# A change to a kernel

A Trainium2 kernel in raw Bass. Each change is traced through the code before it is run; then its result is given, and at the end why.

## The inputs

From the reference program:

~~~python
kernel_name = 'mk_metaformer_d2_conv_nhwc128_3f5a04'
~~~

The reference program's inputs, by name, type and shape:

~~~text
x: float32 [32, 56, 56, 128]
L0_conv_rpb_table: float32 [169, 4]
L0_conv_w_qkv: float32 [384, 128]
L0_conv_w_proj: float32 [128, 128]
L0_conv_b_proj: float32 [128]
L0_ffn_router_w: float32 [128, 8]
L0_ffn_router_b: float32 [8]
L0_ffn_expert_w: float32 [8, 128, 128]
L0_ffn_expert_b: float32 [8, 128]
L1_conv_Wf: float32 [128, 260]
L1_conv_bf: float32 [260]
L1_conv_k0: float32 [3, 3, 1, 128]
L1_conv_k1: float32 [5, 5, 1, 128]
L1_conv_k2: float32 [7, 7, 1, 128]
L1_conv_Wh: float32 [128, 128]
L1_conv_bh: float32 [128]
L1_conv_gamma: float32 [128]
L1_conv_beta: float32 [128]
L1_conv_Wp: float32 [128, 128]
L1_conv_bp: float32 [128]
L1_ffn_W: float32 [128, 128]
L1_ffn_V: float32 [128, 128]
L1_ffn_gamma: float32 [128]
L1_ffn_beta: float32 [128]
~~~

## The kernel

This version passes the check below. Parts that the changes do not touch are left out, as marked.

~~~python
from contextlib import ExitStack
import concourse.bass as bass
from concourse import mybir
F32 = mybir.dt.float32
ALU = mybir.AluOpType
ACT = mybir.ActivationFunctionType
AX = mybir.AxisListType
P = 128
C = 128
IMG = 56
PIX = IMG * IMG
WS = 7
SHIFT = 3
WTOK = WS * WS
HEADS = 4
HD = C // HEADS
EXPERTS = 8
TAPS = (3, 5, 7)
BANK = 512
MANY = 1 << 20
class Step:
# ... lines 22 to 28 left out
    def val(self, scale=1, plus=0):
        return self.loop * (self.unroll * scale) + (self.off * scale + plus)
    def slot(self, n):
        assert self.unroll % n == 0
        return self.off % n
    def turn(self, n, scale=1, plus=0):
        return self.loop * (self.unroll // n * scale) + (self.off // n * scale + plus)
def run_steps(eng, count, unroll, step, ahead=3):
    rounds = (count - 1 - ahead) // unroll
    if rounds < 3:
        for n in range(count):
            step(Step(0, unroll, n), n, n - count)
        return
    for n in range(unroll):
        step(Step(0, unroll, n), n, n - count)
    with eng.Fori(1, rounds) as it:
        for u in range(unroll):
            step(Step(it, unroll, u), MANY, -MANY)
    for n in range(rounds * unroll, count):
        step(Step(0, unroll, n), n, n - count)
def hold(eng, sem, value, ticks):
    eng.wait_ge(sem, value)
    eng.sem_inc(ticks, 1)
class Stage:
    def __init__(self, nc, name):
        self.nc, self.name, self.ctx, self.used = nc, name, ExitStack(), []
    def sb(self, name, shape):
        return self.ctx.enter_context(self.nc.sbuf_tensor(f"{self.name}_{name}", shape, F32))
    def ps(self, name, shape):
        return self.ctx.enter_context(self.nc.psum_tensor(f"{self.name}_{name}", shape, F32))
    def sem(self, name):
        self.used.append(self.ctx.enter_context(self.nc.semaphore(f"{self.name}_{name}")))
        return self.used[-1]
    def sems(self, name, n):
        return [self.sem(f"{name}{i}") for i in range(n)]
# ... lines 64 to 72 left out
def dram(ap, offset, dims):
    return bass.AP(ap.tensor, offset, [list(d) for d in dims])
def row_to_all(ap, n, offset=0):
    return dram(ap, offset, [(0, P), (1, n)])
def attention_stage(nc, B, x_win, w_qkv_t, w_proj_t, b_proj, rpb_rev, shift_mask, ident, x1):
    N = B * 8
    PAIRS, W = 4, 8
    SCALE = float(HD) ** -0.5
    EPS = 1e-6
    U = 8
    S = Stage(nc, "att")
    with S.ctx:
        idn = S.sb("idn", [P, P])
# ... lines 86 to 92 left out
        xin = S.sb("xin", [P, 8, PAIRS, C])
        stat = S.sb("stat", [P, 4, PAIRS, 6])
        mv = S.sb("mv", [P, 4, PAIRS, 2])
        rstd = S.sb("rstd", [P, 4, PAIRS])
        xn = S.sb("xn", [P, 4, PAIRS, C])
# ... lines 98 to 102 left out
        pr = S.sb("pr", [P, PAIRS * HEADS, 64])
# ... lines 104 to 113 left out
        const_in = S.sem("const_in")
        ticks = S.sem("ticks")
# ... lines 116 to 120 left out
        x_in = S.sems("x_in", 8)
# ... lines 122 to 125 left out
        centred = S.sem("centred")
# ... lines 127 to 129 left out
        xT_out, q_out, k_out, v_out = (S.sem(f"{n}_out") for n in ("xT", "q", "k", "v"))
# ... lines 131 to 147 left out
        def _(sp):
# ... lines 149 to 162 left out
            def load(n):
                s = n.slot(8)
                for odd in range(2):
                    src = dram(x_win, n.val(W * WTOK * C, odd * WTOK * C),
                               [(C, WTOK), (2 * WTOK * C, PAIRS), (1, C)])
                    sp.dma_start(xin[odd * 64:odd * 64 + WTOK, s, :, :], src).then_inc(x_in[s], 16)
            def step(n, first, last):
                if first == 0:
                    for k in range(6):
                        load(n + k)
                if last < -6:
                    if first >= 2:
                        hold(sp, x1_ready, n.val(1, -1), ticks)
                    load(n + 6)
                hold(sp, x1_ready, n.val(1, 1), ticks)
                for pair in range(PAIRS):
                    for odd in range(2):
                        off = n.val(WS * IMG * C, (2 * pair + odd) * WS * C)
                        sp.dma_start(dram(x1, off, [(IMG * C, WS), (C, WS), (1, C)]),
                                     x1s[odd * 64:odd * 64 + WTOK, n.slot(2), pair, :]).then_inc(x1_out[n.slot(2)], 16)
# ... lines 183 to 210 left out
            def step(n, first, last):
                if first == 0:
                    norm(n)
                    norm(n + 1)
                if last < -2:
                    if first >= 2:
                        pool.wait_ge(xT_out, n.val(1, -1))
                        pool.sem_inc(ticks, 1)
                    norm(n + 2)
# ... lines 220 to 268 left out
        def _(dve):
# ... lines 270 to 273 left out
            dve.wait_ge(const_in, 80)
            dve.wait_ge(rel_in, 32)
            for kind in range(2):
                for h in range(HEADS):
                    dve.tensor_tensor(bias[:, kind, h, :].rearrange("p (q j) -> p q j", j=WTOK),
                                      mask[:, kind, :].rearrange("p (q j) -> p q j", j=WTOK),
                                      relb[:, h, :].unsqueeze(1).to_broadcast([P, PAIRS, WTOK]),
                                      ALU.add).then_inc(bias_built, 1)
            def layer_stats(n):
                a, s = n.slot(4), n.slot(8)
                dve.wait_ge(x_in[s], n.turn(8, 32, 32))
                for t in range(PAIRS):
                    dve.bn_stats(stat[:, a, t, :], xin[:, s, t, :]).then_inc(stats_part, 1)
# ... lines 287 to 290 left out
            def softmax_front(n, kind):
                dve.wait_ge(scored, n.val(1, 1))
                dve.tensor_tensor(sc[:].rearrange("p (q h) j -> p h q j", h=HEADS)[:, :, :, 0:WTOK],
                                  psc[:, :, 0:PAIRS * WTOK].rearrange("p h (q j) -> p h q j", j=WTOK),
                                  bias[:, kind, :, :].rearrange("p h (q j) -> p h q j", j=WTOK), ALU.add).then_inc(biased, 1)
                dve.wait_ge(biased, n.val(1, 1))
                dve.tensor_reduce(mx[:], sc[:, :, 0:WTOK], AX.X, ALU.max).then_inc(maxed, 1)
                dve.wait_ge(maxed, n.val(1, 1))
                dve.tensor_tensor(sc[:, :, 0:WTOK], sc[:, :, 0:WTOK],
                                  mx[:].unsqueeze(2).to_broadcast([P, HEADS * PAIRS, WTOK]),
                                  ALU.subtract).then_inc(shifted, 1)
            def softmax_back(n):
                dve.wait_ge(exped, n.val(1, 1))
                dve.tensor_reduce(sm[:], pr[:, :, 0:WTOK], AX.X, ALU.add).then_inc(summed, 1)
                dve.wait_ge(summed, n.val(1, 1))
                dve.reciprocal(rs[:], sm[:]).then_inc(inverted, 1)
                dve.wait_ge(inverted, n.val(1, 1))
                dve.tensor_tensor(pr[:, :, 0:WTOK], pr[:, :, 0:WTOK],
                                  rs[:].unsqueeze(2).to_broadcast([P, HEADS * PAIRS, WTOK]),
                                  ALU.mult).then_inc(probs, 1)
            def residual(n, first):
                dve.wait_ge(projected, n.val(1, 1))
                dve.wait_ge(bproj_added, n.val(1, 1))
                if first >= 2:
                    dve.wait_ge(x1_out[n.slot(2)], n.turn(2, 16 * W))
                dve.tensor_tensor(x1s[:, n.slot(2), :, :].rearrange("p q c -> p (q c)"), pb[:, 1, :],
                                  xin[:, n.slot(8), :, :].rearrange("p q c -> p (q c)"), ALU.add).then_inc(x1_ready, 1)
            dve.wait_ge(bias_built, 2 * HEADS)
            def step(n, first, last):
                kind = n.slot(8) == 7
                if first == 0:
                    for k in range(3):
                        layer_stats(n + k)
                softmax_front(n, int(kind))
                if last < -3:
                    if first >= 1:
                        dve.wait_ge(normed, n.val())
                        dve.sem_inc(ticks, 1)
                    layer_stats(n + 3)
                softmax_back(n)
                if first >= 1:
                    residual(n - 1, first - 1)
                if last == -1:
                    residual(n, first)
            run_steps(dve, N, U, step)
        @block.tensor
        def _(pe):
            pe.wait_ge(const_in, 80)
            pe.wait_ge(zeroed_v, 2)
            pe.wait_ge(zeroed_p, 11)
            def turn(n, first):
                pe.wait_ge(normed, n.val(1, 1))
                if first >= 1:
                    pe.wait_ge(k_out, n.val())
                for t in range(PAIRS):
                    ins = pe.transpose(pf[:, 0, t * P:(t + 1) * P], xn[:, n.slot(4), t, :], idn[:])
                ins.then_inc(f0_full, 1)
            def qk(n, first):
                pe.wait_ge(xT_out, n.val(1, 1))
# ... lines 350 to 373 left out
            def turn_probs(n, first):
# ... lines 375 to 377 left out
                for half in range(2):
                    if half == 1 and first >= 1:
                        hold(pe, x1_ready, n.val(), ticks)
                    for pair in range(PAIRS):
                        at = pair * HEADS + 2 * half
# ... lines 383 to 404 left out
            def step(n, first, last):
                if first == 0:
                    turn(n, 0)
                    qk(n, 0)
                    values(n)
                if last < -1:
                    turn(n + 1, 1)
# ... lines 412 to 424 left out
                    attend(n)
                    project(n)
            run_steps(pe, N, U, step)
def expert_stage(nc, B, x1, router_w, router_b, expert_w, expert_b, erank, ident, x2):
    T = 7
    GROUP = T * P
    N = B * PIX // GROUP
# ... lines 432 to 458 stand in the diff
        one = S.sb("one", [P, 2, T, E])
# ... lines 460 to 471 stand in the diff
        paired = S.sb("paired", [P, 2, 2, C])
        others = S.sb("others", [P, 2, C])
        px = S.ps("px", [P, 2, BANK])
        pr = S.ps("pr", [P, BANK])
        pe_out = S.ps("pe_out", [P, 2, 2, BANK])
# ... lines 477 to 525 stand in the diff
                    hold(pool, normed_act, n.val(1, -1), ticks)
                hold(pool, stats, n.val(1, 1), ticks)
                pool.tensor_scalar(rstd[:, a, :], mv[:, a, :, 1], EPS, None, ALU.add).then_inc(eps_added, 1)
                pool.wait_ge(eps_added, n.val(1, 1))
                pool.tensor_tensor(rstd[:, a, :], rstd[:, a, :], halfneg[:], ALU.pow).then_inc(rstd_done, 1)
            def norm(n, t):
# ... lines 532 to 538 stand in the diff
                hold(pool, scaled_ready, n.val(T, t + 1), ticks)
                pool.tensor_tensor(paired[:, b, :, :], scaled[:, b, 0:2, :], scaled[:, b, 2:4, :], ALU.add)\
                    .then_inc(paired_ready, 1)
            def join(n, t, first):
                b = (n.off * T + t) % 2
                if first >= 1 or t >= 2:
                    hold(pool, mixed, n.val(T, t - 1), ticks)
                pool.wait_ge(paired_ready, n.val(T, t + 1))
                pool.tensor_tensor(others[:, b, :], paired[:, b, 0, :], paired[:, b, 1, :], ALU.add)\
                    .then_inc(others_ready, 1)
            def step(n, first, last):
                if first == 0:
                    for k in range(2):
                        scale(n + k, k)
                        for t in range(TP):
                            norm(n + k, t)
                for t in range(T):
                    pair(n, t, first)
                    if 1 <= t <= TP and last < -2:
                        norm(n + 2, t - 1)
                    join(n, t, first)
                    if t == 0 and last < -2:
                        scale(n + 2, first + 2)
                        hold(pool, turned[1], n.val(1, 1), ticks)
            run_steps(pool, N, U, step, 4)
        @block.scalar
# ... lines 565 to 571 stand in the diff
            def norm(n):
# ... lines 573 to 593 stand in the diff
                    ins = act.activation(scaled[:, b, e, :], pe_out[:, b, 1, e * C:(e + 1) * C], ACT.Identity, scale=g)
# ... lines 595 to 624 stand in the diff
                a = n.slot(2)
                hold(dve, rstd_done, n.val(1, 1), ticks)
                dve.scalar_tensor_tensor(out=nmean[:, a, TP:T], in0=mv[:, a, TP:T, 0], scalar=-1.0, in1=rstd[:, a, TP:T],
                                         op0=ALU.mult, op1=ALU.mult).then_inc(nmean_done, 1)
            def layer_stats_end(n):
                a = n.slot(2)
                hold(dve, stats_part, n.val(T, T), ticks)
                for t in range(T):
                    ins = dve.bn_aggr(mv[:, a, t, :], stat[:, a, t, :])
                ins.then_inc(stats, 1)
            ranks = rank[:].unsqueeze(1).to_broadcast([P, T, E])
            def wide(x):
                return x.unsqueeze(2).to_broadcast([P, T, E])
# ... lines 638 to 675 stand in the diff
            def route_between(n, t, place, more):
# ... lines 677 to 709 stand in the diff
                route_between(n, t, 2, more)
                hold(dve, mixing, n.val(T * MIX, MIX * t + 1), ticks)
                gated(n, t, 3, odd[:, b, :])
                route_between(n, t, 3, more)
                if first >= 1 or t >= 1:
                    add_others(n, t - 1)
                route_between(n, t, 4, more)
                hold(dve, mixing, n.val(T * MIX, MIX * t + 2), ticks)
                gated(n, t, 2, acc[:, n.slot(3), t, :])
                route_between(n, t, 5, more)
            def tile_of(n, t):
                m, u = (n, t) if t >= 0 else (n - 1, T - 1)
                return acc[:, m.slot(3), u, :], (n.off * T + t) % 2
            def add_odd(n, t):
                a, b = tile_of(n, t)
                hold(dve, mixing, n.val(T * MIX, MIX * (t + 1)), ticks)
                dve.tensor_tensor(a, a, odd[:, b, :], ALU.add).then_inc(joined, 1)
            def add_others(n, t):
# ... lines 728 to 730 left out
                dve.tensor_tensor(a, a, others[:, b, :], ALU.add).then_inc(mixed, 1)
            def step(n, first, last):
                if first == 0:
                    for k in range(3):
                        if k >= 1:
                            negate(n + k - 1)
                        if k == 2:
                            hold(dve, normed, n.val(TP, TP), ticks)
                        layer_stats(n + k, 0, T)
# ... lines 740 to 746 stand in the diff
                    if last < -2 and t == 2:
                        negate(n + 2)
                    if last < -3 and t == 5:
                        hold(dve, normed, n.val(TP, 2 * TP), ticks)
# ... lines 751 to 759 stand in the diff
                    layer_stats_end(n + 3)
# ... lines 761 to 773 stand in the diff
            def logits(n, first):
                pe.wait_ge(xT_out[1], n.val(1, 1))
                if first >= 1:
                    pe.wait_ge(routing, n.val(ROUTE_OPS))
# ... lines 778 to 796 stand in the diff
                    hold(pe, mixing, n.val(T * 4, 4 * (t - 1)), ticks)
                    hold(pe, scaled_ready, n.val(T, t - 1), ticks)
                for half in range(2):
                    ins = pe.matmul(pe_out[:, b, half, :], xnT[:, n.slot(2), t, :],
                                    we[:, half * 4:half * 4 + 4, :].rearrange("d e c -> d (e c)"), start=True, stop=True)
                ins.then_inc(expert_done, 1)
            def step(n, first, last):
# ... lines 804 to 811 stand in the diff
                        if t == 0:
# ... lines 813 to 822 stand in the diff
GROUPS = C // QUAD
ODD = IMG // 2 + 1
EVEN = IMG // 2
BLOCKS = (2, 3, 5)
FURTHEST = (64, 128, 256)
G_LEN = tuple(P - 1 + P * b for b in BLOCKS)
G_OFF = (0, G_LEN[0], G_LEN[0] + G_LEN[1])
# ... lines 830 to 834 left out
def load_rolled(eng, dst, pitch, src, n, rows, sem):
    for half in range(2):
        for row, tile, tiles in rows[half]:
            for col, w0, ws in COLS:
                p0 = half * pitch + w0
                eng.dma_start(dst[p0:p0 + ws, tile:tile + tiles, :],
                              dram(src, n.val(PIX * C, (row * IMG + col) * C),
                                   [(C, ws), (2 * IMG * C, tiles), (1, C)])).then_inc(sem, 16)
def focal_input_stage(nc, B, x2, Wf, bf, edge_mask, ident, q, c0, gates):
    EPS = 1e-6
    OUT = 2 * C + 4
    CH = 4
    CHUNKS = [(t, min(CH, ODD - t)) for t in range(0, ODD, CH)]
    NCH = len(CHUNKS)
    assert CHUNKS[-1][1] == 1
    N = B * NCH
    U = 2 * NCH
    AHEAD = 4 + NCH
    S = Stage(nc, "foc")
    with S.ctx:
        idn = S.sb("idn", [P, P])
# ... lines 856 to 860 left out
        xin = S.sb("xin", [P, 2, ODD, C])
        stat = S.sb("stat", [P, CH, 6])
        mv = S.sb("mv", [P, 4, CH, 2])
        rstd = S.sb("rstd", [P, 4, CH])
        nmean = S.sb("nmean", [P, 4, CH])
        xn = S.sb("xn", [P, 2, 4, C])
# ... lines 867 to 870 left out
        px = S.ps("px", [P, 2, BANK])
        py = S.ps("py", [P, 2, 2, BANK])
        ticks = S.sem("ticks")
        const_in = S.sem("const_in")
        zeroed = S.sem("zeroed")
        filled = S.sem("filled")
        cbias_built = S.sem("cbias_built")
        x_in = S.sems("x_in", 2)
        stats_part, stats, eps_added, rstd_done = (S.sem(f"{k}") for k in ("stats_part", "stats", "eps_added", "rstd_done"))
        nmean_done = S.sem("nmean_done")
        normed, turned, xT_out = S.sem("normed"), S.sem("turned"), S.sem("xT_out")
        made, ctx_read, gates_read, q_read = S.sem("made"), S.sem("ctx_read"), S.sem("gates_read"), S.sem("q_read")
        q_biased = S.sem("q_biased")
        q_out, c_out, g_out = S.sems("q_out", 2), S.sems("c_out", 2), S.sems("g_out", 2)
# ... lines 885 to 887 left out
        def pairs(n):
            t0, tn = CHUNKS[n.off % NCH]
# ... lines 890 to 893 left out
        def _(sp):
            for dst, src in ((idn[:], ident), (wf[:], Wf), (bias[:], row_to_all(bf, OUT)), (edge[:], edge_mask)):
                sp.dma_start(dst, src).then_inc(const_in, 16)
# ... lines 897 to 927 left out
        def _(pool):
            for s in range(2):
                pool.memset(xin[:, s, :, :], 0.0).then_inc(zeroed, 1)
            pool.memset(halfneg[:], -0.5).then_inc(filled, 1)
            pool.wait_ge(filled, 1)
            pool.wait_ge(const_in, 64)
            def scale(n, first):
# ... lines 935 to 938 left out
                pool.tensor_scalar(rstd[:, a, 0:tn], mv[:, a, 0:tn, 1], EPS, None, ALU.add).then_inc(eps_added, 1)
                pool.wait_ge(eps_added, n.val(1, 1))
                pool.tensor_tensor(rstd[:, a, 0:tn], rstd[:, a, 0:tn], halfneg[:, 0:tn], ALU.pow).then_inc(rstd_done, 1)
            def add_bias(n):
                m, c = image(n)
                t0, tn = CHUNKS[c]
                hold(pool, q_read, n.val(2, 2), ticks)
                x = qs[:, m.slot(2), t0:t0 + tn, :]
                pool.tensor_tensor(x, x, bias[:, 0:C].unsqueeze(1).to_broadcast([P, tn, C]), ALU.add).then_inc(q_biased, 1)
            def step(n, first, last):
                if first == 0:
                    for k in range(4):
                        scale(n + k, k)
                if last < -4:
                    scale(n + 4, first + 4)
                add_bias(n)
            run_steps(pool, N, U, step, AHEAD)
        @block.scalar
        def _(act):
            act.wait_ge(const_in, 64)
            def normalise(n, first):
                m, c = image(n)
                t0, tn = CHUNKS[c]
                act.wait_ge(nmean_done, n.val(1, 1))
                if first >= 2:
                    act.sem_inc(ticks, 1)
# ... lines 965 to 969 left out
            def turned_out(n, first):
                tn = CHUNKS[n.off % NCH][1]
                act.wait_ge(turned, n.val(1, 1))
                if first >= 2:
                    act.sem_inc(ticks, 1)
                    act.wait_ge(made, n.val(2, -2))
                act.activation(xnT[:, n.slot(2), 0:tn * P], px[:, n.slot(2), 0:tn * P], ACT.Copy).then_inc(xT_out, 1)
            def step(n, first, last):
# ... lines 978 to 986 left out
                if c == 0 and first >= 2 * NCH:
                    act.wait_ge(q_out[m.slot(2)], m.turn(2, 32))
                    act.sem_inc(ticks, 1)
                for y, t, tn, up, value in pairs(n):
                    act.wait_ge(gates_read, value)
                    act.activation(qs[:, m.slot(2), t:t + tn, :], py[:, y, 0:tn, 0:C], ACT.Copy).then_inc(q_read, up)
            run_steps(act, N, U, step, AHEAD)
        @block.vector
        def _(dve):
            dve.wait_ge(const_in, 64)
            for k in range(4):
                dve.tensor_scalar(cbias[:, k, :], bias[:, C:2 * C], edge[:, k:k + 1], None, ALU.mult).then_inc(cbias_built, 1)
            dve.wait_ge(cbias_built, 4)
            def layer_stats(n):
                m, c = image(n)
                t0, tn = CHUNKS[c]
# ... lines 1003 to 1043 left out
        def _(pe):
            pe.wait_ge(const_in, 64)
            def turn(n, first):
                tn = CHUNKS[n.off % NCH][1]
                hold(pe, normed, n.val(1, 1), ticks)
                if first >= 2:
                    hold(pe, xT_out, n.val(1, -1), ticks)
                for t in range(tn):
                    ins = pe.transpose(px[:, n.slot(2), t * P:(t + 1) * P], xn[:, n.slot(2), t, :], idn[:])
                ins.then_inc(turned, 1)
            def step(n, first, last):
                if first == 0:
                    turn(n, 0)
                if last < -1:
                    turn(n + 1, first + 1)
                pe.wait_ge(xT_out, n.val(1, 1))
                t0, _ = CHUNKS[n.off % NCH]
                for y, t, tn, up, value in pairs(n):
                    if first >= 1:
                        hold(pe, gates_read, n.val(2, y - 1), ticks)
                        hold(pe, q_read, n.val(2, y - 1), ticks)
                    for j in range(tn):
                        at = (t + j - t0) * P
                        ins = pe.matmul(py[:, y, j, 0:OUT], xnT[:, n.slot(2), at:at + P], wf[:], start=True, stop=True)
                    ins.then_inc(made, up)
            run_steps(pe, N, U, step, AHEAD)
def convolution_stage(nc, B, c0, gates, kernels, gap_mask, ctx_all):
    N = C
    HALF = B // 2
    U = 8
# ... lines 1074 to 1077 left out
    S = Stage(nc, "conv")
    with S.ctx:
        gvec = S.sb("gvec", [C, G_ALL])
        ones = S.sb("ones", [P, P])
        gap = S.sb("gap", [P, 1])
        gate = S.sb("gate", [P, 4, B, EVEN])
# ... lines 1084 to 1100 left out
        ticks = S.sem("ticks")
        zeroed = S.sem("zeroed")
        taps_in, gvec_out = S.sem("taps_in"), S.sem("gvec_out")
        const_in = S.sem("const_in")
# ... lines 1105 to 1117 left out
        def _(sp):
            sp.wait_ge(zeroed, 1)
            for k, size in enumerate(TAPS):
                r = size // 2
                at = G_OFF[k] + P - 1 + FURTHEST[k] - r * ROW - r
# ... lines 1123 to 1139 left out
            def load(g):
                s = g.slot(2)
                sp.dma_start(cin[:, s, :, :, :].rearrange("p b j c -> p (b j c)"),
                             dram(c0, g.val(P * B * ODD * PER), [(B * ODD * PER, P), (1, B * ODD * PER)]))\
                  .then_inc(c0_in[s], 16)
                hold(sp, rows_made[s], g.turn(2, 48, 48), ticks)
                sp.dma_start(toep[:, s, :, :], dram(rows_dram, s * PER * P * T_ALL, [(T_ALL, P), (P * T_ALL, PER), (1, T_ALL)]))\
                  .then_inc(toep_in[s], 16)
# ... lines 1148 to 1174 left out
            def step(n, first, last):
                pool.wait_ge(activated[1], n.val(1, 1))
                if first >= 1:
                    pool.sem_inc(ticks, 1)
                    pool.wait_ge(combined, n.val())
                pool.tensor_tensor(g2[:], c2[:, n.slot(2), :, 2:2 + EVEN], gate[:, 1, :, :], ALU.mult).then_inc(gated2, 1)
            run_steps(pool, N, U, step, AHEAD)
        @block.scalar
        def _(act):
# ... lines 1184 to 1190 left out
            def gelu(k, n, first):
                dst, slots = (c1, c2, c3)[k], (4, 2, 2)[k]
# ... lines 1193 to 1269 left out
            def step(n, first, last):
                if first >= 1:
                    combine(n - 1, first - 1)
                if last < -1:
                    first_gate(n, first)
                    products(n, first)
            run_steps(dve, N + 1, U, step, AHEAD)
        @block.tensor
        def _(pe):
            pe.wait_ge(zeroed, 4)
            def convolve(k, n, first, group_first):
# ... lines 1281 to 1292 left out
                for blk in order:
# ... lines 1294 to 1297 left out
                    for half in range(2):
                        b = slice(half * HALF, (half + 1) * HALF)
                        if k == 0:
                            src = cch[:, n.slot(4), b, below:below + EVEN]
                        else:
                            src = (c1, c2)[k - 1][:, n.slot((4, 2)[k - 1]), b, below + i0:below + i1]
                        ins = pe.matmul(pc[k][:, half, 0:HALF * EVEN].rearrange("p (b i) -> p b i", i=EVEN)[:, :, i0:i1],
                                        w, src, start=(blk == order[0]), stop=(blk == order[-1]), skip_group_check=True)
# ... lines 1306 to 1312 left out
            def step(n, first, last):
                if first == 0:
                    convolve(0, n, 0, 0)
                    convolve(0, n + 1, 1, 0)
                    convolve(1, n, 0, 0)
                if last < -3:
                    convolve(0, n + 2, first + 2, 0)
                if first >= 1:
                    average(n - 1, first - 1)
                if last < -2:
                    convolve(1, n + 1, first + 1, 0)
                if last < -1:
                    convolve(2, n, first, 0)
            run_steps(pe, N + 1, U, step, AHEAD)
def focal_output_stage(nc, B, ctx_all, q, x2, Wh, bh, gamma, beta, Wp, bp, ident, x3, gram):
    TOK = 2 * IMG
    CH = 4
    NCH = EVEN // CH
    EPS, EPS_T = 1e-3, 1e-5
    N = B * NCH
    U = 2 * NCH
    AHEAD = 3 + NCH
    S = Stage(nc, "mod")
    with S.ctx:
        idn = S.sb("idn", [P, P])
# ... lines 1338 to 1349 left out
        xin = S.sb("xin", [TOK, 2, EVEN, C])
# ... lines 1351 to 1356 left out
        mv = S.sb("mv", [TOK, 2, 2, CH, 2])
# ... lines 1358 to 1365 left out
        ticks = S.sem("ticks")
        const_in, filled = S.sem("const_in"), S.sem("filled")
        scaled, beta_wide, bias_made, bias_built = (S.sem(k) for k in ("scaled", "beta_wide", "bias_made", "bias_built"))
        c_in, q_in, x_in = S.sems("c_in", 2), S.sems("q_in", 2), S.sems("x_in", 2)
        x_biased = S.sem("x_biased")
        turned, cT_out, modulated = S.sem("turned"), S.sem("cT_out"), S.sem("modulated")
        biased, gated = S.sem("biased"), S.sem("gated")
# ... lines 1373 to 1378 left out
        CONSTS = 16 * 7
# ... lines 1380 to 1444 left out
            def step(n, first, last):
                if first == 0:
                    for k in range(3):
                        rsqrt(n + k, 0, EPS, k)
                    add_bias(n)
                    rsqrt(n, 1, EPS_T, 0)
                    add_bias(n + 1)
                if last < -3:
                    rsqrt(n + 3, 0, EPS, first + 3)
                if last < -1:
                    rsqrt(n + 1, 1, EPS_T, first + 1)
                if last < -2:
                    add_bias(n + 2)
# ... lines 1458 to 1657 left out
def recurrent_stage(nc, B, x3, gram, W, w_t, v_t, gamma, beta, ident, out):
    TC = 16
    N = PIX // TC
    COLS_ = TC * B
    SUB = 4
    TT = TC // SUB
    ROWS = TT * B
    EPS, EPS_T = 1e-5, 1e-5
    COUNT = float(B * PIX)
    U = 4
    S = Stage(nc, "rec")
    with S.ctx:
        idn = S.sb("idn", [P, P])
# ... lines 1671 to 1684 left out
        xin = S.sb("xin", [ROWS, 4, SUB, C])
        stat = S.sb("stat", [ROWS, SUB, 6])
        mv = S.sb("mv", [ROWS, 2, SUB, 2])
        rstd = S.sb("rstd", [ROWS, 2, SUB])
        xn = S.sb("xn", [ROWS, 2, SUB, C])
# ... lines 1690 to 1697 left out
        ticks = S.sem("ticks")
        const_in, filled, setup = S.sem("const_in"), S.sem("filled"), S.sem("setup")
        setup_pe, setup_pool = S.sem("setup_pe"), S.sem("setup_pool")
        x_in = S.sems("x_in", 4)
        stats_part, stats, eps_added, rstd_done, normed = (S.sem(k) for k in ("stats_part", "stats", "eps_added", "rstd_done", "normed"))
        turned, xT_out = S.sem("turned"), S.sem("xT_out")
# ... lines 1704 to 1708 left out
        CONSTS = 16 * 7
# ... lines 1710 to 1717 left out
            def load(n):
                for sub in range(SUB):
                    move(x3, n, xin[:, n.slot(4), sub, :], sub, x_in[n.slot(4)])
            def step(n, first, last):
                if first == 0:
                    for k in range(3):
                        load(n + k)
                if last < -3:
                    if first >= 1:
                        hold(sp, res_made, n.val(), ticks)
                    load(n + 3)
                hold(sp, res_made, n.val(1, 1), ticks)
                for sub in range(SUB):
                    move(out, n, res[:, n.slot(2), sub, :], sub, stored[n.slot(2)])
# ... lines 1732 to 1755 left out
            def step(n, first, last):
                if first == 0:
                    norm(n)
                    norm(n + 1)
                if last < -2:
                    pool.wait_ge(turned, n.val(1, 1))
                    norm(n + 2)
# ... lines 1763 to 1765 left out
            def step(n, first, last):
                a = n.slot(2)
                for t in range(TC):
                    cs = slice(t * B, (t + 1) * B)
                    if t == 0 and first >= 2:
                        act.wait_ge(y_turned, n.val(1, -1))
                        act.sem_inc(ticks, 1)
                    act.wait_ge(added, n.val(TC, t + 1))
                    act.activation(yT[:, a, cs], ph[:, a, cs], ACT.Sigmoid).then_inc(moved, 1)
# ... lines 1775 to 1907 left out
    x1 = scratch("x1", B * PIX, C)
# ... lines 1909 to 1912 left out
    gates = scratch("gates", P, 4, B, EVEN)
# ... lines 1914 to 1941 left out
        "erank": np.tile(np.arange(EXPERTS, 0, -1).astype(np.float32), (P, 1)),
# ... lines 1943 to 1986 left out
~~~

## The check

Each version is built for the chip and then run in the instruction-level simulator with its race detector on. The run must end, and the outputs must be finite and agree with the reference within bounds. A version can fail by a data race, a semaphore race, a deadlock, NaN or inf, wrong values, a read of memory that it has not written, or a refusal by the build. The simulator fills memory that was never written with NaN and refuses most reads of bytes that still belong to an earlier tile.

## Change 1, to the kernel above

~~~diff
--- before.py
+++ after.py
@@ -432,27 +432,26 @@
     EPS = 1e-5
     E = EXPERTS
     NOT_CHOSEN = -1e38
-    ROUTE_OPS = 19
-    GAP_READY = 13
+    ROUTE_OPS = 15
+    GAP_READY = 8
     TP = 5
     U = 6
     S = Stage(nc, "moe")
     with S.ctx:
         idn = S.sb("idn", [P, P])
         wr = S.sb("wr", [C, E])
-        br = S.sb("br", [P, E])
+        wr_last = S.sb("wr_last", [C, E])
         we = S.sb("we", [C, E, C])
-        be = S.sb("be", [E, C])
+        we_last = S.sb("we_last", [C, E, C])
         rank = S.sb("rank", [P, E])
         halfneg = S.sb("halfneg", [P, T])
-        xin = S.sb("xin", [P, 3, T, C])
+        xin = S.sb("xin", [P, 6, T, C])
         stat = S.sb("stat", [P, 2, T, 6])
         mv = S.sb("mv", [P, 2, T, 2])
         rstd = S.sb("rstd", [P, 2, T])
         nmean = S.sb("nmean", [P, 2, T])
         xn = S.sb("xn", [P, 2, T, C])
         xnT = S.sb("xnT", [C, 2, T, P])
-        logit = S.sb("logit", [P, T, E])
         rest = S.sb("rest", [P, T, E])
         hit = S.sb("hit", [P, 2, T, E])
         ranked = S.sb("ranked", [P, 2, T, E])
@@ -460,12 +459,9 @@
         best = S.sb("best", [P, 2, T])
         top = S.sb("top", [P, 2, T])
         gap = S.sb("gap", [P, T])
-        second = S.sb("second", [P, T])
-        total = S.sb("total", [P, T])
         share = S.sb("share", [P, 2, T])
         part = S.sb("part", [P, 2, T, E])
         gate = S.sb("gate", [P, 2, T, E])
-        gateT = S.sb("gateT", [E, T, P])
         acc = S.sb("acc", [P, 3, T, C])
         odd = S.sb("odd", [P, 2, C])
         scaled = S.sb("scaled", [P, 2, 4, C])
@@ -477,49 +473,55 @@
         ticks = S.sem("ticks")
         const_in = S.sem("const_in")
         filled = S.sem("filled")
-        x_in = S.sems("x_in", 3)
+        centred = S.sem("centred")
+        x_in = S.sems("x_in", 6)
         stats_part, stats = S.sem("stats_part"), S.sem("stats")
         eps_added, rstd_done, normed = S.sem("eps_added"), S.sem("rstd_done"), S.sem("normed")
         nmean_done, normed_act = S.sem("nmean_done"), S.sem("normed_act")
         turned, xT_out = S.sems("turned", 2), S.sems("xT_out", 2)
         logits_made = S.sem("logits_made")
         routing = S.sem("routing")
-        second_ready = S.sem("second_ready")
-        gates_turned, gT_out = S.sems("gates_turned", 2), S.sems("gT_out", 2)
-        bias_made, acc_begun = S.sems("bias_made", 2), S.sems("acc_begun", 2)
+        shares_ready = S.sem("shares_ready")
         expert_done = S.sem("expert_done")
         mixing, joined, mixed = S.sem("mixing"), S.sem("joined"), S.sem("mixed")
         scaled_ready, paired_ready, others_ready = S.sem("scaled_ready"), S.sem("paired_ready"), S.sem("others_ready")
         x2_out = S.sems("x2_out", 3)
         block = S.block()
         HALVES = ((0, 4), (4, T))
+        MIX = 4
         CONSTS = 16 * 6
+        BIASES = 16 * 2
         @block.sync
         def _(sp):
-            for dst, src in ((idn[:], ident), (wr[:], router_w), (br[:], row_to_all(router_b, E)),
+            for dst, src in ((idn[:], ident), (wr[:], router_w), (wr_last[:], row_to_all(router_w, E, (C - 1) * E)),
                              (we[:], dram(expert_w, 0, [(C, C), (C * C, E), (1, C)])),
-                             (be[:], expert_b), (rank[:], erank)):
+                             (we_last[:], dram(expert_w, (C - 1) * C, [(0, C), (C * C, E), (1, C)])), (rank[:], erank)):
                 sp.dma_start(dst, src).then_inc(const_in, 16)
+            sp.wait_ge(centred, 2)
+            sp.dma_start(wr[C - 1:C, :], dram(router_b, 0, [(E, 1), (1, E)])).then_inc(const_in, 16)
+            sp.dma_start(we[C - 1:C, :, :], dram(expert_b, 0, [(E * C, 1), (C, E), (1, C)])).then_inc(const_in, 16)
             def load(n):
-                sp.dma_start(xin[:, n.slot(3), :, :], dram(x1, n.val(GROUP * C), [(T * C, P), (1, T * C)]))\
-                  .then_inc(x_in[n.slot(3)], 16)
-            def step(n, first, last):
-                if first == 0:
-                    for k in range(min(3, N)):
+                sp.dma_start(xin[:, n.slot(6), :, :], dram(x1, n.val(GROUP * C), [(T * C, P), (1, T * C)]))\
+                  .then_inc(x_in[n.slot(6)], 16)
+            def step(n, first, last):
+                if first == 0:
+                    for k in range(min(4, N)):
                         load(n + k)
-                if last < -3:
-                    hold(sp, acc_begun[1], n.val(1, 1), ticks)
-                    load(n + 3)
+                if last < -4:
+                    if first >= 2:
+                        hold(sp, mixing, n.val(T * MIX, -T * MIX), ticks)
+                    load(n + 4)
                 hold(sp, mixed, n.val(T, T), ticks)
                 sp.dma_start(dram(x2, n.val(GROUP * C), [(T * C, P), (1, T * C)]), acc[:, n.slot(3), :, :])\
                   .then_inc(x2_out[n.slot(3)], 16)
-            run_steps(sp, N, U, step, 4)
+            run_steps(sp, N, U, step, 5)
             for s in range(3):
                 sp.wait_ge(x2_out[s], 16 * ((N + 2 - s) // 3))
         @block.gpsimd
         def _(pool):
             pool.memset(halfneg[:], -0.5).then_inc(filled, 1)
-            pool.wait_ge(filled, 1)
+            pool.memset(xn[:], 1.0).then_inc(filled, 1)
+            pool.wait_ge(filled, 2)
             def scale(n, first):
                 a = n.slot(2)
                 if first >= 2:
@@ -532,7 +534,7 @@
                 a = n.slot(2)
                 if t == 0:
                     hold(pool, rstd_done, n.val(1, 1), ticks)
-                pool.tensor_scalar(xn[:, a, t, :], xin[:, n.slot(3), t, :], mv[:, a, t, 0:1],
+                pool.tensor_scalar(xn[:, a, t, 0:C - 1], xin[:, n.slot(6), t, 0:C - 1], mv[:, a, t, 0:1],
                                    rstd[:, a, t:t + 1], ALU.subtract, ALU.mult).then_inc(normed, 1)
             def pair(n, t, first):
                 b = (n.off * T + t) % 2
@@ -565,7 +567,8 @@
         def _(act):
             def front(n, first):
                 if first >= 1:
-                    act.wait_ge(mixed, n.val(T, -T))
+                    act.wait_ge(expert_done, n.val(T, -T))
+                    act.sem_inc(ticks, 1)
                 for b, (t0, t1) in enumerate(HALVES):
                     act.wait_ge(turned[b], n.val(1, 1))
                     act.activation(xnT[:, n.slot(2), t0:t1, :], px[:, b, 0:(t1 - t0) * P], ACT.Copy).then_inc(xT_out[b], 1)
@@ -573,21 +576,20 @@
                 a = n.slot(2)
                 hold(act, nmean_done, n.val(1, 1), ticks)
                 for t in range(TP, T):
-                    ins = act.activation(xn[:, a, t, :], xin[:, n.slot(3), t, :], ACT.Identity,
+                    ins = act.activation(xn[:, a, t, 0:C - 1], xin[:, n.slot(6), t, 0:C - 1], ACT.Identity,
                                          bias=nmean[:, a, t:t + 1], scale=rstd[:, a, t:t + 1])
                 ins.then_inc(normed_act, 1)
-            def second_weight(n):
+            def shares(n):
                 act.wait_ge(routing, n.val(ROUTE_OPS, GAP_READY))
-                act.activation(second[:], gap[:], ACT.Exp).then_inc(second_ready, 1)
-            def gates(n):
-                for b, (t0, t1) in enumerate(HALVES):
-                    act.wait_ge(gates_turned[b], n.val(1, 1))
-                    act.activation(gateT[:, t0:t1, :], px[0:E, b, 0:(t1 - t0) * P], ACT.Copy).then_inc(gT_out[b], 1)
+                act.activation(share[:, 0, :], gap[:], ACT.Sigmoid, scale=-1.0)
+                act.activation(share[:, 1, :], gap[:], ACT.Sigmoid).then_inc(shares_ready, 1)
             def pick(n, t, first):
                 b = (n.off * T + t) % 2
                 if first >= 1 or t >= 2:
                     act.wait_ge(paired_ready, n.val(T, t - 1))
                     act.sem_inc(ticks, 1)
+                if t == 0:
+                    hold(act, routing, n.val(ROUTE_OPS, ROUTE_OPS), ticks)
                 act.wait_ge(expert_done, n.val(T, t + 1))
                 for e in range(4):
                     g = gate[:, n.slot(2), t, 4 + e:5 + e]
@@ -595,30 +597,30 @@
                 ins.then_inc(scaled_ready, 1)
             def step(n, first, last):
                 if first == 0:
+                    act.wait_ge(filled, 2)
                     norm(n)
                     norm(n + 1)
                     front(n, 0)
-                    second_weight(n)
-                    gates(n)
+                    shares(n)
                 for t in range(T):
                     pick(n, t, first)
                     if last < -1:
                         if t == 0:
                             front(n + 1, first)
-                        if t == 3:
-                            second_weight(n + 1)
-                        if t == 5:
-                            gates(n + 1)
+                        if t == 2:
+                            shares(n + 1)
                     if t == 4 and last < -2:
                         norm(n + 2)
             run_steps(act, N, U, step, 4)
         @block.vector
         def _(dve):
             dve.wait_ge(const_in, CONSTS)
+            dve.tensor_tensor(wr[:], wr[:], wr_last[:], ALU.subtract).then_inc(centred, 1)
+            dve.tensor_tensor(we[:], we[:], we_last[:], ALU.subtract).then_inc(centred, 1)
             def layer_stats(n, t0, t1):
-                a, s = n.slot(2), n.slot(3)
+                a, s = n.slot(2), n.slot(6)
                 if t0 == 0:
-                    hold(dve, x_in[s], n.turn(3, 16, 16), ticks)
+                    hold(dve, x_in[s], n.turn(6, 16, 16), ticks)
                 for t in range(t0, t1):
                     dve.bn_stats(stat[:, a, t, :], xin[:, s, t, :]).then_inc(stats_part, 1)
             def negate(n):
@@ -638,38 +640,30 @@
             def route(n, k):
                 if k == 0:
                     dve.wait_ge(logits_made, n.val(1, 1))
-                    ins = dve.tensor_tensor(logit[:], pr[:, 0:T * E].rearrange("p (t e) -> p t e", e=E),
-                                            br[:].unsqueeze(1).to_broadcast([P, T, E]), ALU.add)
-                    ins.then_inc(routing, 1)
-                    return
-                if k == 13:
-                    hold(dve, second_ready, n.val(1, 1), ticks)
-                dve.wait_ge(routing, n.val(ROUTE_OPS, k))
-                i = 0 if k <= 6 else 1
-                x, at = (logit, rest)[i], (1, 7)[i]
-                if k == at:
-                    ins = dve.tensor_reduce(best[:, i, :], x[:], AX.X, ALU.max)
-                elif k == at + 1:
-                    ins = dve.tensor_tensor(hit[:, i, :, :], x[:], wide(best[:, i, :]), ALU.is_equal)
-                elif k == at + 2:
+                else:
+                    dve.wait_ge(routing, n.val(ROUTE_OPS, k))
+                if k == 12:
+                    hold(dve, shares_ready, n.val(1, 1), ticks)
+                logit = pr[:, 0:T * E].rearrange("p (t e) -> p t e", e=E)
+                i = 0 if k <= 5 else 1
+                x = (logit, rest[:])[i]
+                if k in (0, 6):
+                    ins = dve.tensor_reduce(best[:, i, :], x, AX.X, ALU.max)
+                elif k in (1, 8):
+                    ins = dve.tensor_tensor(hit[:, i, :, :], x, wide(best[:, i, :]), ALU.is_equal)
+                elif k in (2, 9):
                     ins = dve.tensor_tensor(ranked[:, i, :, :], hit[:, i, :, :], ranks, ALU.mult)
-                elif k == at + 3:
+                elif k in (3, 10):
                     ins = dve.tensor_reduce(top[:, i, :], ranked[:, i, :, :], AX.X, ALU.max)
-                elif k == at + 4:
+                elif k in (4, 11):
                     ins = dve.tensor_tensor(one[:, i, :, :], ranked[:, i, :, :], wide(top[:, i, :]), ALU.is_equal)
-                elif k == 6:
+                elif k == 5:
                     ins = dve.scalar_tensor_tensor(out=rest[:], in0=one[:, 0, :, :], scalar=NOT_CHOSEN,
-                                                   in1=logit[:], op0=ALU.mult, op1=ALU.add)
-                elif k == 12:
+                                                   in1=logit, op0=ALU.mult, op1=ALU.add)
+                elif k == 7:
                     ins = dve.tensor_tensor(gap[:], best[:, 1, :], best[:, 0, :], ALU.subtract)
-                elif k == 13:
-                    ins = dve.tensor_scalar(total[:], second[:], 1.0, None, ALU.add)
-                elif k == 14:
-                    ins = dve.reciprocal(share[:, 0, :], total[:])
-                elif k == 15:
-                    ins = dve.tensor_tensor(share[:, 1, :], share[:, 0, :], second[:], ALU.mult)
-                elif k in (16, 17):
-                    ins = dve.tensor_tensor(part[:, k - 16, :, :], one[:, k - 16, :, :], wide(share[:, k - 16, :]), ALU.mult)
+                elif k in (12, 13):
+                    ins = dve.tensor_tensor(part[:, k - 12, :, :], one[:, k - 12, :, :], wide(share[:, k - 12, :]), ALU.mult)
                 else:
                     ins = dve.tensor_tensor(gate[:, n.slot(2), :, :], part[:, 0, :, :], part[:, 1, :, :], ALU.add)
                 ins.then_inc(routing, 1)
@@ -677,33 +671,26 @@
                 k = 6 * (t - 1) + place - 4
                 if more and 0 <= k < ROUTE_OPS:
                     route(n + 1, k)
-            def begin(n, first):
-                if first >= 2:
-                    dve.wait_ge(x2_out[n.slot(3)], n.turn(3, 16))
-                for b, (t0, t1) in enumerate(HALVES):
-                    dve.wait_ge(bias_made[b], n.val(1, 1))
-                    dve.tensor_tensor(acc[:, n.slot(3), t0:t1, :],
-                                      px[:, b, 0:(t1 - t0) * C].rearrange("p (t c) -> p t c", c=C),
-                                      xin[:, n.slot(3), t0:t1, :], ALU.add).then_inc(acc_begun[b], 1)
-            MIX = 4
-            def gated(n, t, e, into, start=False):
+            def gated(n, t, e, into, start=False, onto=None):
                 g = gate[:, n.slot(2), t, e:e + 1]
                 src = pe_out[:, (n.off * T + t) % 2, 0, e * C:(e + 1) * C]
                 if start:
                     dve.tensor_scalar(into, src, g, None, ALU.mult).then_inc(mixing, 1)
                 else:
-                    dve.scalar_tensor_tensor(out=into, in0=src, scalar=g, in1=into, op0=ALU.mult, op1=ALU.add)\
+                    dve.scalar_tensor_tensor(out=into, in0=src, scalar=g, in1=into if onto is None else onto, op0=ALU.mult, op1=ALU.add)\
                        .then_inc(mixing, 1)
             def mix(n, t, first, more):
                 b = (n.off * T + t) % 2
                 if first >= 1 or t >= 2:
                     hold(dve, joined, n.val(T, t - 1), ticks)
+                if t == 0:
+                    hold(dve, routing, n.val(ROUTE_OPS, ROUTE_OPS), ticks)
                 dve.wait_ge(expert_done, n.val(T, t + 1))
                 gated(n, t, 1, odd[:, b, :], start=True)
                 route_between(n, t, 0, more)
-                if t == 0:
-                    hold(dve, acc_begun[1], n.val(1, 1), ticks)
-                gated(n, t, 0, acc[:, n.slot(3), t, :])
+                if t == 0 and first >= 3:
+                    hold(dve, x2_out[n.slot(3)], n.turn(3, 16), ticks)
+                gated(n, t, 0, acc[:, n.slot(3), t, :], onto=xin[:, n.slot(6), t, :])
                 route_between(n, t, 1, more)
                 if first >= 1 or t >= 1:
                     add_odd(n, t - 1)
@@ -740,7 +727,6 @@
                         layer_stats_end(n + k)
                     for k in range(ROUTE_OPS):
                         route(n, k)
-                    begin(n, 0)
                 more = last < -1
                 for t in range(T):
                     mix(n, t, first, more)
@@ -751,9 +737,7 @@
                         layer_stats(n + 3, 0, 4)
                     if last < -3 and t == 6:
                         layer_stats(n + 3, 4, T)
-                if more:
-                    begin(n + 1, first + 1)
-                else:
+                if not more:
                     add_odd(n, T - 1)
                     add_others(n, T - 1)
                 if last < -3:
@@ -761,13 +745,13 @@
             run_steps(dve, N, U, step, 4)
         @block.tensor
         def _(pe):
-            pe.wait_ge(const_in, CONSTS)
+            pe.wait_ge(const_in, CONSTS + BIASES)
             def turn(n, first):
                 hold(pe, normed_act, n.val(1, 1), ticks)
                 pe.wait_ge(normed, n.val(TP, TP))
                 for b, (t0, t1) in enumerate(HALVES):
                     if first >= 1:
-                        pe.wait_ge(acc_begun[b], n.val())
+                        pe.wait_ge(xT_out[b], n.val())
                     for t in range(t0, t1):
                         ins = pe.transpose(px[:, b, (t - t0) * P:(t - t0 + 1) * P], xn[:, n.slot(2), t, :], idn[:])
                     ins.then_inc(turned[b], 1)
@@ -778,19 +762,6 @@
                 for t in range(T):
                     ins = pe.matmul(pr[:, t * E:(t + 1) * E], xnT[:, n.slot(2), t, :], wr[:], start=True, stop=True)
                 ins.then_inc(logits_made, 1)
-            def turn_gates(n):
-                pe.wait_ge(routing, n.val(ROUTE_OPS, ROUTE_OPS))
-                for b, (t0, t1) in enumerate(HALVES):
-                    for t in range(t0, t1):
-                        ins = pe.transpose(px[0:E, b, (t - t0) * P:(t - t0 + 1) * P], gate[:, n.slot(2), t, :], idn[:])
-                    ins.then_inc(gates_turned[b], 1)
-            def gated_bias(n):
-                for b, (t0, t1) in enumerate(HALVES):
-                    pe.wait_ge(gT_out[b], n.val(1, 1))
-                    for t in range(t0, t1):
-                        ins = pe.matmul(px[:, b, (t - t0) * C:(t - t0 + 1) * C], gateT[:, t, :], be[:],
-                                        start=True, stop=True)
-                    ins.then_inc(bias_made[b], 1)
             def experts(n, t, first):
                 b = (n.off * T + t) % 2
                 if first >= 1 or t >= 2:
@@ -804,8 +775,6 @@
                 if first == 0:
                     turn(n, 0)
                     logits(n, 0)
-                    turn_gates(n)
-                    gated_bias(n)
                 for t in range(T):
                     experts(n, t, first)
                     if last < -1:
@@ -813,10 +782,6 @@
                             turn(n + 1, 1)
                         if t == 1:
                             logits(n + 1, 1)
-                        if t == 5:
-                            turn_gates(n + 1)
-                        if t == 6:
-                            gated_bias(n + 1)
             run_steps(pe, N, U, step, 4)
 ROW = 64
 QUAD = 4
~~~

### Trace

1. Hunks in order.
   - Constants: `ROUTE_OPS` 19 to 15, `GAP_READY` 13 to 8.
   - Buffers: `br`, `be`, `logit`, `second`, `total`, `gateT` go; `wr_last`, `we_last` come; `xin` has 6 slots.
   - Semaphores: `centred`, `shares_ready`, six `x_in`; nine of the gate/bias/`acc_begun`/`second_ready` ones go.
   - SP: six constant loads, a wait on `centred`, two bias-row loads; loads run four ahead.
   - Pool: memset of `xn` to 1.0; norm writes columns 0..126.
   - ACT: `front` waits on `expert_done`; `shares` uses two Sigmoids; `pick` waits on `routing`.
   - DVE: subtracts from `wr` and `we`; a 15-op route; no `begin`; `gated` takes `onto=xin`.
   - PE: waits for 128, `turn` waits on `xT_out`, gate transposes and bias matmuls go.

2. Arithmetic of the folded bias. A normalised row sums to zero over 128 channels, so x_127·w_127 equals minus the sum of x_c·w_127 over c<127. The new product is sum of x_c(w_c − w_127) plus 1·bias. Row 127 of `wr` and `we` becomes the bias and column 127 of `xn` is 1.0. `(C - 1) * E` is the last router row. `(C - 1) * C` with (C*C, E) is the last input row of each expert. The sum matches, apart from fp32 rounding.

3. Does PE see the final weights? DVE waits `CONSTS` = 96, exactly six DMAs. It subtracts twice, `centred` = 2. SP waits 2, then overwrites `wr[C - 1:C, :]` and `we[C - 1:C, :, :]`. PE waits 96 + 32 = 128. The 96 wait cannot be met by the bias DMAs, since they are issued only after it. The chain DVE, SP, DMA, PE orders every byte.

4. Who writes column 127 of `xn`? `pool.memset(xn[:], 1.0)` raises `filled` to 2; Pool waits for 2 before any norm and ACT has `act.wait_ge(filled, 2)` before its first norm. PE follows both through `normed` and `normed_act`. Later norms leave column 127 alone. The all-ones row of `xnT` is therefore always initialised.

5. `xin` reuse. Initial loads fill slots 0..3; n=0 and n=1 load 4 and 5 into fresh slots. At n=2, load 6 goes to slot 0 after `mixing` ≥ 56 − 28 = 28, all four ops of all seven tiles of group 0. For n, the value is 28(n−1), closing group n−2, whose slot (n−2)%6 is the target. Pool and ACT norms of that group precede `normed`/`normed_act`, the transposes, the experts and then the mixing. The last load is at n=N−5. `run_steps` with ahead 5 leaves at least six steps after the loop, so no loop trip loads too far. `x_in[s]` is waited at `turn(6,16,16)` = 16, 32 and so on, and its next increment follows the old wait through the same chain.

6. Could loading late hang DVE? DVE step n reads stats of n+3, loaded by SP step n−1, which needs `mixed` of group n−2. That group's last add is issued in DVE step n−1 at t=0. At n=0 group 3 is already loaded; at n=1 group 4 was issued before SP's first `mixed` wait. No cycle.

7. Route order. k=0 reduces PSUM logits to best0; 1 hit, 2 ranked, 3 top, 4 one; 5 makes `rest`; 6 best1; 7 gap; 8..11 hit, ranked, top, one for the second; 12 and 13 parts; 14 gate. `i` is 0 through k=5 and 1 after, so `x` is right at 1 and 8. Each op waits for its predecessor's count. Each has at most one PSUM tensor input, legal for VectorE by the Trainium skill's PSUM page. After k=7 `routing` is 15n+8, matching `GAP_READY`. `more` trips: t=1 place 4 gives k=0, t=4 place 0 gives k=14, so all fifteen are issued.

8. Does route(n+1, 0), which waits only on `logits_made`, overwrite `best` still being read? It issues at t=1 of step n, after `hold(dve, routing, n.val(ROUTE_OPS, ROUTE_OPS), ticks)` at t=0. All of group n is complete there, covering `one`, `rest`, `part` and the `gate` read as scalar. PE's `logits(n+1)` waits 15(n+1), so bank `pr` is not rewritten before its readers.

9. Shares. gap = second − first; sigmoid(−gap) is 1/(1+exp(gap)), and sigmoid(gap) is the second weight. The increment sits on the second activation; the Trainium skill gives ScalarE as strict FIFO. k=12 holds `shares_ready` ≥ n+1. ACT rewrites `share` only after route(n+1,7), later than part ops of n. gap is rewritten at k=7, after k=12 of n had waited for ACT.

10. Cycle at ACT t=2? `shares(n+1)` needs k=7, issued at DVE t=2 place 5. DVE needs expert 2 and others of tile 1. ACT has already issued pick 0, 1 and 2; Pool's pair and join of tile 1 need only those. PE's logits for n+1 need `front`, placed at ACT t=0. It advances.

11. `gate` slots. Gate n+1 overwrites the slot of n−1 at step n, t=4. ACT's pick of (n−1, 6) feeds `scaled_ready`, pair, join, and `add_others(n, -1)` at t=0. The wait lines of `add_others` are left out; independently, PE expert tile (n,1) holds `scaled_ready` at 7n, which is all of n−1, and DVE waits for that tile's `expert_done`. ACT's new `hold` at t=0 orders its reads after k=14.

12. `front` and `px`. `front(n+1)` overwrites the `xnT` slot of n−1 and waits `expert_done` ≥ 7n, the end of group n−1; its logits came earlier on PE. For group 1 the slot is fresh. `turn(m)` waits `xT_out[b]` ≥ m, so bank b was copied for m−1. DVE no longer touches `px`. Banks stay exclusive.

13. `acc`. The first write of tile t is gate 0 with `onto=xin`, preserving the residual; DVE had waited `x_in` for it. Slot reuse: n=3 waits `x2_out[0]` ≥ 16, n=6 waits 32. t=0 adds before that touch group n−1 only. The e=2 op waits `mixing` 4t+2, after the e=0 write. This store dependence trails by three groups and cannot block.

14. Space: `xin` adds 3·3584 = 10752 bytes and `we_last` 4096, while `gateT` and `be` free 4096; the stage's large tiles sum to well under 100 KiB of about 208 KiB. Semaphores fall by four. Operands are fp32 and legal for their engines.

15. Every suspicion closes. The riskiest access is the in-place weight rewrite together with the reused `xin` slot: `const_in` at 128 closes the first and `mixing` at 28(n−1) the second. A small residual risk is a rounding-induced top-two flip. The forecast is a pass.

Verdict before the run: it passes the check (chance of passing: 91 in 100).

### Result

The version passed the check. It also gave the right result on a Trainium2 chip.

## Why change 1 passed

A near version failed with a data race:

~~~text
RaceCondition: Single-core race (core 0)
READ(moe_gate) without proper synchronization with prior op WRITE(moe_gate) which is DVE instruction #3912, but this READ is only synchronized with DVE instructions through #3911.
Prior Instruction I-8608 : DVE TensorTensor wait:S[moe_routing]>=14 out=[dt.float32@moe_gate_set:[[112, 128], [1, 56]]] in=[dt.float32@moe_part_set:[[112, 128], [1, 56]], dt.float32@moe_part_set+56:[[112, 128], [1, 56]]] op=AluOpType.add  update:S[moe_routing]++1
[cut]
~~~

From that version to this one:

~~~diff
--- before.py
+++ after.py
@@ -589,4 +589,6 @@
                     act.wait_ge(paired_ready, n.val(T, t - 1))
                     act.sem_inc(ticks, 1)
+                if t == 0:
+                    hold(act, routing, n.val(ROUTE_OPS, ROUTE_OPS), ticks)
                 act.wait_ge(expert_done, n.val(T, t + 1))
                 for e in range(4):
@@ -682,4 +684,6 @@
                 if first >= 1 or t >= 2:
                     hold(dve, joined, n.val(T, t - 1), ticks)
+                if t == 0:
+                    hold(dve, routing, n.val(ROUTE_OPS, ROUTE_OPS), ticks)
                 dve.wait_ge(expert_done, n.val(T, t + 1))
                 gated(n, t, 1, odd[:, b, :], start=True)
~~~

The easiest place to break was the first read of `gate`. The passing kernel routed it through other waits: `turn_gates` waited for all of `routing`, ACT's `gates` waited on `gates_turned`, and DVE's `begin` waited on `bias_made` and raised `acc_begun`, which the mixing awaited. Change 1 removes that chain, so the reads of `gate` in group 0 need a new order on both readers; here each gets its own completion wait.

`hold(act, routing, n.val(ROUTE_OPS, ROUTE_OPS), ticks)` and its DVE twin supply it at t == 0. For group 0 both wait for 15, the count after all fifteen route ops.

The near version lacked both lines. Its message names the k = 14 add, `wait:S[moe_routing]>=14`, writing `moe_gate`, and says the read was synchronised only through #3911 while the writer was #3912. The reader is cut off. It is likely DVE's own scalar read in `gated`, since DVE's last routing wait covers the op before the add. ACT's `pick` read had no routing wait there either.

The rule that a DVE operation does not make its result safe for the next DVE reader without a semaphore comes from the Trainium skill's VectorE page, and the message agrees. The near version on a chip: not run.

The trace in hindsight. Steps 8 and 11 decided it: they close the DVE and ACT reads of `gate` by the two `routing` holds at t == 0.

Step 13 is false in "`t=0` adds before that touch group n−1 only": in `mix`, `add_odd` and `add_others` come after the e = 0 `gated` call, so no add precedes it in that tile. They still touch group n−1, so the conclusion stands.

Step 10 is too narrow in "need only those": from the second group on, `join` of tile 1 also holds `mixed` at 7n. DVE issues the add that meets it at t = 0, before its t = 2, so there is still no cycle.

The other counts agree on recounting: 128 for PE's constants, 28(n−1) for the `xin` reload, 15 route ops, 10752 bytes of `xin` growth, four fewer semaphores.

Step 11 noted that the waits of `add_others` were left out and closed on `scaled_ready` at 7n instead. The run settles step 15's doubt about a top-two flip for the tested inputs.

To carry over. When a change removes a round trip through other engines that lay between a write and its readers, check that each reading engine, the writer's own VectorE included, still has a wait that covers the last write, on its count or through other waits, or on the writer's own engine an explicit drain.
